# A change to a kernel

A Trainium2 kernel in raw Bass. Each change is traced through the code before it is run; then its result is given, and at the end why.

## The inputs

From the reference program:

~~~python
kernel_name = 'mk_perceiver_d1_seqx_r8_638a38'
~~~

The reference program's inputs, by name, type and shape:

~~~text
x: float32 [128, 32, 256]
ctx_1024: float32 [128, 257, 128]
L0_xattn_Wq: float32 [256, 2048]
L0_xattn_Wk: float32 [128, 2048]
L0_xattn_Wv: float32 [128, 2048]
L0_xattn_Wo: float32 [2048, 256]
L0_xattn_gq: float32 [128]
L0_xattn_gk: float32 [128]
L0_attn_mu_x: float32 [256]
L0_attn_Wx1: float32 [256, 160]
L0_attn_Wx2: float32 [5, 32, 256]
L0_attn_Wr: float32 [256, 128]
L0_attn_Ww1: float32 [256, 64]
L0_attn_Ww2: float32 [64, 128]
L0_attn_bw: float32 [128]
L0_attn_Wk: float32 [256, 128]
L0_attn_Wv: float32 [256, 256]
L0_attn_Wg: float32 [256, 256]
L0_attn_bonus: float32 [32, 4]
L0_attn_gn_w: float32 [8]
L0_attn_gn_b: float32 [8]
L0_attn_Wo: float32 [256, 256]
L0_ffn_w_gate: float32 [1024, 256]
L0_ffn_w_up: float32 [1024, 256]
L0_ffn_w_down: float32 [256, 1024]
~~~

## The kernel

This version passes the check below. Parts that the changes do not touch are left out, as marked.

~~~python
from contextlib import ExitStack
import concourse.bass as bass
from concourse import mybir
F32=mybir.dt.float32; F32R=mybir.dt.float32r; BF16=mybir.dt.bfloat16; I32=mybir.dt.int32
ACT=mybir.ActivationFunctionType; ALU=mybir.AluOpType; AX=mybir.AxisListType
P=128
def new_semaphore(nc, held, name):
    held.append(nc.alloc_semaphore(name))
    return held[-1]
def ge(eng, sem, val):
    if isinstance(val, int) and val <= 0: return
    eng.wait_ge(sem, val)
def wait_apart(eng, mark, const, *waits):
    for sem, val in waits:
# ... lines 15 to 19 left out
def make_identity(eng, ident, sem):
    eng.memset(ident[:, :], 0.0).then_inc(sem, 1)
# ... lines 22 to 28 stand in the diff
    GROUPS = B // 4
    HALF = 4 * P
    CH = N // 2
    with ExitStack() as st:
        sb = lambda n, s, d: st.enter_context(nc.sbuf_tensor(n, s, d))
# ... lines 34 to 40 stand in the diff
        ct_hi = [sb(f"kn_ct_hi{i}", [P, HALF], F32R) for i in range(2)]
        ct_lo = [sb(f"kn_ct_lo{i}", [P, HALF], F32R) for i in range(2)]
        sq = [sb(f"kn_sq{i}", [P, CH], F32) for i in range(2)]
        ssq = [sb(f"kn_ssq{i}", [P, 8 * H], F32) for i in range(2)]
        ms = sb("kn_ms", [P, 8 * H], F32)
        rk = [sb(f"kn_rk{i}", [P, 8 * H], F32) for i in range(2)]
# ... lines 47 to 60 left out
        keys_ready, sq_ready, ssq_ready = sem("keys_ready"), sem("sq_ready"), sem("ssq_ready")
# ... lines 62 to 68 stand in the diff
            sp.dma_start(wk[:, :], wk_dram).then_inc(wk_loaded, 16)
# ... lines 70 to 75 left out
            def store_rk(i, s):
                g = 2 * i + s
                sp.wait_ge(rkt_copied, g + 1)
                for half in range(2):
                    dst = rk_dram[bass.ds(4 * g, 4), :, half * P:(half + 1) * P].rearrange("b h s -> (b h) s")
                    sp.dma_start(dst, rkT[s][4 * half * H:4 * (half + 1) * H, :]).then_inc(rkt_stored[s], 16)
# ... lines 82 to 87 stand in the diff
                    store_rk(i, s)
# ... lines 89 to 92 left out
            sp.wait_ge(step_ready, 4 * GROUPS + 4)
# ... lines 94 to 99 stand in the diff
        def _(pe):
# ... lines 101 to 276 left out
PER = 8
def query_norms(nc, held, x_dram, wq_hi, wq_lo, xT_dram, rq_dram):
    B, SQ, DIM = x_dram.shape
    N = wq_hi.shape[2]
    H = N // P
    PARTS = N // 512
    TILES = B * SQ // P
    x_tok = x_dram.rearrange("b q d -> (b q) d")
    with ExitStack() as st:
        def sb(n, s, d=F32): return st.enter_context(nc.sbuf_tensor("qn_" + n, s, d))
        def pb(n): return st.enter_context(nc.psum_tensor("qn_" + n, [P, 512], F32))
# ... lines 288 to 295 stand in the diff
        qss = [sb(f"qss{n}", [P, H]) for n in range(2)]
        ms = sb("ms", [P, H])
        rq = sb("rq", [P, TILES, H])
# ... lines 299 to 304 left out
        stats_ready, mv_ready, norm_ready, xln_ready = sem("stats_ready"), sem("mv_ready"), sem("norm_ready"), sem("xln_ready")
# ... lines 306 to 334 left out
            def queries(t, c):
                m = PARTS * t + c
                ge(pe, qsq_ready, m - 3)
                r = slice(c * 512, (c + 1) * 512)
                for a in range(2):
                    hi, lo = xT_hi[t % 2][:, a, :], xT_lo[t % 2][:, a, :]
                    pe.matmul(b_q[m % 4][:, :], hi, wq_hi[:, a, r], start=(a == 0), stop=False)
                    pe.matmul(b_q[m % 4][:, :], hi, wq_lo[:, a, r], start=False, stop=False)
                    mm = pe.matmul(b_q[m % 4][:, :], lo, wq_hi[:, a, r], start=False, stop=(a == 1))
                mm.then_inc(q_ready, 1)
# ... lines 345 to 354 left out
        def _(act):
            def normalise(t):
# ... lines 357 to 363 stand in the diff
                ge(act, q_ready, PARTS * (t - 1))
# ... lines 365 to 382 left out
        def _(dve):
            def statistics(t):
                n = t % 2
# ... lines 386 to 393 stand in the diff
                ge(dve, q_ready, PARTS * (t - 1))
# ... lines 395 to 397 left out
            def sums(t, c):
# ... lines 399 to 401 left out
                dve.wait_ge(qsq_ready, m + 1)
# ... lines 403 to 426 stand in the diff
                pool.wait_ge(norm_ready, 3 * t + 2)
                pool.tensor_scalar(shift[n][:, :], mv[n][:, 0:1], rstd[n][:, 0:1], -1.0, ALU.mult, ALU.mult).then_inc(norm_ready, 1)
            def inverse_root(t):
                pool.wait_ge(qss_ready, PARTS * (t + 1))
                ge(pool, rq_ready, 2 * t)
# ... lines 432 to 452 stand in the diff
    QUADS = B // 4
    W = SKV + 1
    SCALE = float(P) ** -0.5
    x_tok = x_dram.rearrange("b q d -> (b q) d")
    x1_tok = x1_dram.rearrange("b q d -> (b q) d")
    with ExitStack() as st:
# ... lines 459 to 477 stand in the diff
# ... lines 478 to 481 left out
# ... lines 482 to 500 stand in the diff
                        if last != "k":
                            pe.wait_ge(act_done, by("act", n - 8))
# ... lines 503 to 510 stand in the diff
                            mm = pe.transpose(b[:, u * P:(u + 1) * P], wq[:, a, h * P:(h + 1) * P], ident[:, :])
# ... lines 512 to 525 left out
# ... lines 526 to 532 stand in the diff
                    mm.then_inc(filled, 1)
            @block.scalar
            def _(act):
                for n, (kind, k) in enumerate(STEPS):
# ... lines 537 to 546 left out
                    if kind == "vo":
                        out = vo_hi[:, 2 * k:2 * k + 2, :].rearrange("p h i -> p (h i)")
# ... lines 549 to 555 stand in the diff
                for n, (kind, k) in enumerate(STEPS):
# ... lines 557 to 572 left out
        xT = [sb(f"xT{n}", [P, 2, 2, TOK], F32R) for n in range(2)]
        rq_rows = [sb(f"rq_rows{n}", [P, 2, 4, 4], F32) for n in range(2)]
        u_hi, u_lo = sb("u_hi", [P, PER, 4, 4 * SQ], F32R), sb("u_lo", [P, PER, 4, 4 * SQ], F32R)
        rows = [sb(f"rows{n}", [P, 2, C], F32) for n in range(4)]
# ... lines 577 to 595 stand in the diff
# ... lines 596 to 598 left out
        rk_loaded, xT_loaded, rq_loaded, ps_stored, ps_loaded, xres_loaded, x1_stored = \
# ... lines 600 to 605 stand in the diff
# ... lines 606 to 611 left out
        def live(b, n=B):
            return not isinstance(b, int) or 0 <= b < n
        def run(engine, slot):
# ... lines 615 to 618 left out
# ... lines 619 to 625 stand in the diff
        def pairs_ahead(b, bb):
            if isinstance(b, int) and not 0 <= b < B - PER:
                return ()
            n = bb % PER
            return (n - 1, n) if n == PER - 1 else (n - 1,) if n else ()
# ... lines 631 to 636 stand in the diff
# ... lines 637 to 643 left out
        def _(sp):
# ... lines 645 to 658 left out
            def load_rq(i, n):
                ge(sp, sc_used, 4 * PER * (i - 1))
                sp.dma_start(rq_rows[n][:, :, :, :].rearrange("p t g b -> p (t g b)"),
                             rq_dram[bass.ds(i, 1), :, :].rearrange("i p n -> p (i n)")).then_inc(rq_loaded[n], 16)
            def store_stray(Q, n):
# ... lines 664 to 671 stand in the diff
                    sp.dma_start(vs_rows[n][w * 64:(w + 1) * 64, 0, :].bitcast(F32),
                                 vs_dram[0, bass.ds(4 * Q, 4), :, :].rearrange("b h d -> (b h) d")).then_inc(ps_loaded[n], 16)
# ... lines 674 to 679 left out
            def slot(b, bb, r):
                if live(b + 2):
# ... lines 682 to 688 stand in the diff
                    if live(i + 2, SBS):
                        load_x(i + 2, bb // PER)
                if bb % 4 == 2 and live(quad(bb, r) - 1, QUADS):
# ... lines 692 to 694 left out
                    ge(sp, x1_ready, Q - 1)
# ... lines 696 to 703 stand in the diff
# ... lines 704 to 720 left out
        def _(pe):
# ... lines 722 to 726 left out
            def queries(bank, n, x, odd):
                for k in range(2):
                    h = 2 * n + k
                    for a in range(2):
                        mm = triple(bank[:, k * TOK:(k + 1) * TOK], (qk_hi[:, a, h, :], qk_lo[:, a, h, :]),
# ... lines 732 to 782 stand in the diff
                if part == 0:
                    pe.wait_ge(olo_ready, 4 * Q + 4)
# ... lines 785 to 787 left out
                if part == 3:
                    pe.wait_ge(ps_loaded[n], 16 * 11 * uses)
# ... lines 790 to 816 stand in the diff
# ... lines 817 to 821 left out
            for k in range(H // 2):
                ge(pe, vslo_ready, k - 1)
                for v in range(2):
# ... lines 825 to 831 stand in the diff
            def queries(bank, odd, n, done):
                act.wait_ge(u_ready, done)
                act.activation(u_pair(u_hi, odd, n), bank[:, :].rearrange("p (h b q) -> p h b q", h=2, b=PER), ACT.Copy).then_inc(uhi_ready, 1)
# ... lines 835 to 864 stand in the diff
                    if c == 0:
# ... lines 866 to 873 stand in the diff
                queries(b_u0[n % 4], 0, n, n + 1)
# ... lines 875 to 883 left out
        def _(dve):
            def queries(bank, odd, n, done):
                dve.wait_ge(uhi_ready, done)
                dve.tensor_tensor(u_pair(u_lo, odd, n), bank[:, :].rearrange("p (h b q) -> p h b q", h=2, b=PER), u_pair(u_hi, odd, n).bitcast(F32),
                                  ALU.subtract).then_inc(ulo_ready, 1)
            def ctx_lo(b, bb):
# ... lines 890 to 906 stand in the diff
                c, q = bb % 4, bb // 4 % 2
                dve.wait_ge(ohi_ready, b + 1)
                if c == 0:
                    ge(dve, out_ready, quad(bb, r) - 1)
                w = slice(c * SQ, (c + 1) * SQ)
# ... lines 912 to 919 stand in the diff
                        dve.wait_ge(out_ready, Q + 1)
# ... lines 921 to 952 stand in the diff
# ... lines 953 to 967 left out
        def _(pool):
# ... lines 969 to 975 left out
            def last_key(b, bb):
                n = bb % 2
                wait_apart(pool, cell(12 + n), const, (sc_ready, 4 * b - 4))
                for w, s in ((cT_hi, stray_hi), (cT_lo, stray_lo)):
# ... lines 980 to 988 stand in the diff
# ... lines 989 to 994 left out
def time_mixing(nc, held, x1_dram, mu_dram, wx1_dram, wx2_dram, wr_dram, ww1_dram, ww2_dram, bw_dram, wk_dram, wv_dram,
                wg_dram, bonus_dram, gw_dram, gb_dram, wo_dram, x2_dram):
    B, SQ, DIM = x1_dram.shape
    NMIX, RLO = wx2_dram.shape[0:2]
    NH, HQK = bonus_dram.shape
    DK, DV, GLO = wr_dram.shape[1], wv_dram.shape[1], ww1_dram.shape[1]
    HV = gw_dram.shape[0]
    ST = HQK * HV
    T = 4
    GROUPS = SQ // T
    TOK = T * B
    ORDER = [1, 0, 2, 3, 4]
    with ExitStack() as st:
        def sb(n, s, d=F32): return st.enter_context(nc.sbuf_tensor("tm_" + n, s, d))
        def pb(n, w=512): return st.enter_context(nc.psum_tensor("tm_" + n, [P, w], F32))
        def sem(n): return new_semaphore(nc, held, "tm_" + n)
        ident = sb("ident", [P, P])
        wx1 = sb("wx1", [P, 2, NMIX * RLO])
        wx2, wx2l = sb("wx2", [P, DIM]), sb("wx2l", [RLO, DIM])
        wr, wk, wv, wg = sb("wr", [P, 2, DK]), sb("wk", [P, 2, DK]), sb("wv", [P, 2, DV]), sb("wg", [P, 2, DV])
        ww1, ww2 = sb("ww1", [P, 2, GLO]), sb("ww2", [GLO + 1, DK])
        wo = sb("wo", [P, 2, DIM])
# ... lines 1017 to 1022 left out
        total, nmean, ssq, rstd, shiftn = (sb(w, [P, T]) for w in ("total", "nmean", "ssq", "rstd", "shiftn"))
        varx = sb("varx", [P, T])
        xT = [sb(f"xT{n}", [P, 2, B + TOK]) for n in range(2)]
# ... lines 1026 to 1030 left out
        rk = [sb(f"rk{n}", [P, T, 2 * DK]) for n in range(2)]
# ... lines 1032 to 1045 left out
        S = pb("S", ST * NH)
# ... lines 1047 to 1049 left out
        sum_ready, nmean_ready, ssq_ready, norm_ready, xn_ready = (sem(n) for n in ("sum_ready", "nmean_ready", "ssq_ready", "norm_ready", "xn_ready"))
# ... lines 1051 to 1062 left out
        def live(j):
            return 0 <= j < GROUPS
# ... lines 1065 to 1195 left out
            def statistics(j):
                n = j % 2
                act.wait_ge(xg_loaded[n], 16 * (j // 2 + 1))
                ge(act, nmean_ready, j)
                for t in range(T):
                    s = act.activation(junk[:, t, :], xg[n][:, t, :], ACT.Copy, accum_out=total[:, t:t + 1])
                s.then_inc(sum_ready, 1)
                act.wait_ge(nmean_ready, j + 1)
                ge(act, norm_ready, 3 * j)
                for t in range(T):
                    s = act.activation(junk[:, t, :], xg[n][:, t, :], ACT.Square, bias=nmean[:, t:t + 1], accum_out=ssq[:, t:t + 1])
                s.then_inc(ssq_ready, 1)
# ... lines 1208 to 1485 left out
    B, SQ, DIM = x2_dram.shape
# ... lines 1487 to 1489 left out
    TILES = SQ
    with ExitStack() as st:
        def sb(n, s, d=F32, stack=st): return stack.enter_context(nc.sbuf_tensor("ff_" + n, s, d))
        def pb(n, w=512, stack=st): return stack.enter_context(nc.psum_tensor("ff_" + n, [P, w], F32))
        def sem(n): return new_semaphore(nc, held, "ff_" + n)
        ident, identb = sb("ident", [P, P]), sb("identb", [P, P], BF16)
# ... lines 1496 to 1579 left out
        stats, mv, rstd = [sb(f"stats{n}", [P, 6]) for n in range(4)], [sb(f"mv{n}", [P, 2]) for n in range(4)], [sb(f"rstd{n}", [P, 2]) for n in range(4)]
        hT = sb("hT", [P, DIM])
        amax, top, inv, s, cg, cu = ([sb(f"{w}{n}", [P, 1]) for n in range(4)] for w in ("amax", "top", "inv", "s", "cg", "cu"))
# ... lines 1583 to 1590 left out
        b_x, b_y, b_g, b_u = pb("b_x"), pb("b_y"), pb("b_g"), pb("b_u")
# ... lines 1592 to 1596 left out
        stats_ready, mv_ready, rstd_ready = sem("stats_ready"), sem("mv_ready"), sem("rstd_ready")
# ... lines 1598 to 1608 left out
        def live(t):
            return not isinstance(t, int) or 0 <= t < TILES
# ... lines 1611 to 1768 left out
            def statistics(t, n):
                dve.wait_ge(x_loaded[n % 4], 16 * ((t - n % 4) // 4 + 1) if isinstance(t, int) else 4 * (t - n % 4) + 16)
                dve.bn_stats(stats[n % 4][:, :], x[n % 4][:, :]).then_inc(stats_ready, 1)
                wait_apart(dve, cell(n % 4), None, (stats_ready, t + 1), (rstd_ready, 2 * (t - 3)))
                dve.bn_aggr(mv[n % 4][:, :], stats[n % 4][:, :]).then_inc(mv_ready, 1)
# ... lines 1774 to 1840 left out
            def inverse_std(t, n):
                wait_apart(pool, cell(4 + n % 4), const, (mv_ready, t + 1), (quant, QN * (t - 4) + 4))
                pool.tensor_scalar(rstd[n % 4][:, 0:1], mv[n % 4][:, 1:2], EPS, None, ALU.add).then_inc(rstd_ready, 1)
                pool.wait_ge(rstd_ready, 2 * t + 1)
                pool.tensor_tensor(rstd[n % 4][:, 1:2], rstd[n % 4][:, 0:1], mhalf[:, :], ALU.pow).then_inc(rstd_ready, 1)
# ... lines 1846 to 1854 left out
def perceiver_layer(nc, x, ctx, wq, wk, wv, wo, gq, gk, mu, wx1, wx2, wr, ww1, ww2, bw, twk, twv, twg, bonus, gn_w, gn_b, two,
                    w_gate, w_up, w_down, hadamard, out):
    B, SQ, DIM = x.shape
    heads = wk.shape[1] // P
    rk = nc.dram_tensor("key_norms", [B, heads, (ctx.shape[1] + 3) // 4 * 4], F32).ap()
    x1 = nc.dram_tensor("x_after_attention", [B, SQ, DIM], F32).ap()
    x2 = nc.dram_tensor("x_after_mixing", [B, SQ, DIM], F32).ap()
    xT = nc.dram_tensor("normed_columns", [B // PER, P, 2, 2, PER * SQ // P, P], F32).ap()
    rq = nc.dram_tensor("query_norms", [B // PER, P, PER * heads // 4], F32).ap()
# ... lines 1864 to 1875 stand in the diff
    held = []
# ... lines 1877 to 1882 left out
def kernel(**inputs):
# ... lines 1884 to 1891 left out
    rows = _np.arange(128)
    shared = rows[:, None] & rows[None, :]
    odd = sum((shared >> bit) & 1 for bit in range(7)) & 1
    arrays["in_hadamard_dram"] = _np.where(odd, -1.0, 1.0).astype(_np.float32)
    for name, a in arrays.items():
        args.append(nc.dram_tensor(name, a.shape, _mybir.dt.from_np(a.dtype), kind="ExternalInput").ap())
# ... lines 1898 to 1901 left out
~~~

## The check

Each version is built for the chip and then run in the instruction-level simulator with its race detector on. The run must end, and the outputs must be finite and agree with the reference within bounds. A version can fail by a data race, a semaphore race, a deadlock, NaN or inf, wrong values, a read of memory that it has not written, or a refusal by the build. The simulator fills memory that was never written with NaN and refuses most reads of bytes that still belong to an earlier tile. The race detector takes semaphore waits and drains, with what follows from them, as order. Queue order serves between TensorE's matmuls and transposes, except in the row-tile case below; on another engine it does not order a compute instruction's write after an earlier compute instruction's read, whatever the distance. It also counts as data races, when nothing orders them, two engines on one PSUM bank and 32-partition quadrant, reads included; two matmuls from different row tiles of one tiling mode into one bank and quadrant; and two Pool instructions in which different Q7 cores both read or both write the same 16 partitions, the cores being counted from each operand's start partition. A wait on an engine's compute instruction covers its earlier compute instructions. Most reads of SBUF or PSUM bytes last written under another tensor's name are refused, padding included.

## Change 1, to the kernel above

~~~diff
--- before.py
+++ after.py
@@ -22,7 +22,7 @@
     eng.wait_ge(sem, 1)
     eng.affine_select(out=ident[:, :], in_=ident[:, :], compare_op=ALU.not_equal, fill=1.0,
                       base=0, pattern=[[-1, P]], channel_multiplier=1).then_inc(sem, 1)
-def key_norms(nc, held, ctx_dram, wk_dram, rk_dram, wq_dram, wq, wq_hi, wq_lo):
+def key_norms(nc, held, ctx_dram, wk_dram, rk_dram, wq_dram, wv_dram, wo_dram, wq, wk, wv, wo, wq_hi, wq_lo):
     B, SKV, C = ctx_dram.shape
     N = wk_dram.shape[1]
     H = N // P
@@ -34,7 +34,6 @@
         pb = lambda n, s, d: st.enter_context(nc.psum_tensor(n, s, d))
         sem = lambda n: new_semaphore(nc, held, n)
         ident = sb("kn_ident", [P, P], F32)
-        wk = sb("kn_wk", [P, N], F32)
         wk_hi = sb("kn_wk_hi", [P, N], F32R)
         wk_lo = sb("kn_wk_lo", [P, N], F32R)
         rows = [sb(f"kn_rows{i}", [P, 8, C], F32) for i in range(2)]
@@ -62,7 +61,7 @@
         ms_ready, rkt_ready, rkt_copied = sem("ms_ready"), sem("rkt_ready"), sem("rkt_copied")
         rkt_stored = [sem(f"rkt_stored{i}") for i in range(2)]
         stray_stored = sem("stray_stored")
-        wq_loaded, wq_split = sem("wq_loaded"), sem("wq_split")
+        wq_loaded, wq_split, wvo_loaded = sem("wq_loaded"), sem("wq_split"), sem("wvo_loaded")
         block = st.enter_context(nc.Block())
         @block.sync
         def _(sp):
@@ -82,6 +81,8 @@
             load_rows(0, 0)
             load_rows(0, 1)
             sp.dma_start(wq[:, :, :], wq_dram.rearrange("(a p) n -> p a n", p=P)).then_inc(wq_loaded, 16)
+            sp.dma_start(wv[:, :], wv_dram).then_inc(wvo_loaded, 16)
+            sp.dma_start(wo[:, :, :], wo_dram.rearrange("(h p) n -> p h n", p=P)).then_inc(wvo_loaded, 16)
             with sp.Fori(0, GROUPS // 2 - 1) as i:
                 for s in range(2):
                     load_rows(i + 1, s)
@@ -94,6 +95,7 @@
             sp.dma_start(rk_dram[:, :, 2 * P:2 * P + 1], rk[0][0:B, 0:H].rearrange("p (h o) -> p h o", o=1),
                          allow_slow_non_contiguous=True).then_inc(stray_stored, 16)
             sp.wait_ge(stray_stored, 16)
+            sp.wait_ge(wvo_loaded, 32)
             for s in range(2):
                 sp.wait_ge(rkt_stored[s], 16 * 2 * (GROUPS // 2))
         @block.tensor
@@ -288,8 +290,8 @@
         def sem(n): return new_semaphore(nc, held, "qn_" + n)
         ident, mhalf = sb("ident", [P, P]), sb("mhalf", [P, H])
         x = [sb(f"x{n}", [P, DIM]) for n in range(4)]
-        stats, mv = [sb(f"stats{n}", [P, 6]) for n in range(2)], [sb(f"mv{n}", [P, 2]) for n in range(2)]
-        varx, rstd, shift = ([sb(f"{w}{n}", [P, 1]) for n in range(2)] for w in ("varx", "rstd", "shift"))
+        stats, mv = [sb(f"stats{n}", [P, 6]) for n in range(2)], [sb(f"mv{n}", [P, 2]) for n in range(4)]
+        varx, rstd, shift = ([sb(f"{w}{n}", [P, 1]) for n in range(4)] for w in ("varx", "rstd", "shift"))
         xln = [sb(f"xln{n}", [P, DIM]) for n in range(2)]
         xT_hi, xT_lo = ([sb(f"xT_{w}{n}", [P, 2, P], F32R) for n in range(2)] for w in ("hi", "lo"))
         qsq = [sb(f"qsq{n}", [P, 512]) for n in range(4)]
@@ -357,7 +359,7 @@
                 n = t % 2
                 act.wait_ge(norm_ready, 3 * (t + 1))
                 ge(act, x_turned, t - 1)
-                act.activation(xln[n][:, :], x[t % 4][:, :], ACT.Identity, bias=shift[n][:, 0:1], scale=rstd[n][:, 0:1]).then_inc(xln_ready, 1)
+                act.activation(xln[n][:, :], x[t % 4][:, :], ACT.Identity, bias=shift[t % 4][:, 0:1], scale=rstd[t % 4][:, 0:1]).then_inc(xln_ready, 1)
             def x_hi(t):
                 n = t % 2
                 act.wait_ge(x_turned, t + 1)
@@ -386,8 +388,8 @@
                 dve.wait_ge(x_loaded[t % 4], 16 * (t // 4 + 1))
                 dve.bn_stats(stats[n][:, :], x[t % 4][:, :]).then_inc(stats_ready, 1)
                 dve.wait_ge(stats_ready, t + 1)
-                ge(dve, norm_ready, 3 * (t - 1))
-                dve.bn_aggr(mv[n][:, :], stats[n][:, :]).then_inc(mv_ready, 1)
+                ge(dve, norm_ready, 3 * (t - 3))
+                dve.bn_aggr(mv[t % 4][:, :], stats[n][:, :]).then_inc(mv_ready, 1)
             def x_lo(t):
                 n = t % 2
                 dve.wait_ge(xhi_ready, t + 1)
@@ -403,24 +405,24 @@
                 dve.tensor_reduce(qss[t % 2][:, 4 * c:4 * c + 4], qsq[m % 4][:, :].rearrange("p (h d) -> p h d", d=P), AX.X, ALU.add)\
                     .then_inc(qss_ready, 1)
             dve.memset(mhalf[:, :], -0.5).then_inc(const_ready, 1)
-            statistics(0)
-            statistics(1)
+            for t in range(3):
+                statistics(t)
             x_lo(0)
             for t in range(TILES):
                 for c in range(PARTS):
                     sums(t, c)
                     if c == 0 and t + 1 < TILES:
                         x_lo(t + 1)
-                    if c == 1 and t + 2 < TILES:
-                        statistics(t + 2)
+                    if c == 1 and t + 3 < TILES:
+                        statistics(t + 3)
         @block.gpsimd
         def _(pool):
             make_identity(pool, ident, ident_ready)
             pool.wait_ge(const_ready, 1)
             def inverse_std(t):
-                n = t % 2
+                n = t % 4
                 pool.wait_ge(mv_ready, t + 1)
-                ge(pool, xln_ready, t - 1)
+                ge(pool, xln_ready, t - 3)
                 pool.tensor_scalar(varx[n][:, :], mv[n][:, 1:2], 1e-5, None, ALU.add).then_inc(norm_ready, 1)
                 pool.wait_ge(norm_ready, 3 * t + 1)
                 pool.tensor_tensor(rstd[n][:, :], varx[n][:, :], mhalf[:, 0:1], ALU.pow).then_inc(norm_ready, 1)
@@ -432,21 +434,21 @@
                 pool.tensor_scalar(ms[:, :], qss[t % 2][:, :], 1.0 / P, 1e-5, ALU.mult, ALU.add).then_inc(rq_ready, 1)
                 pool.wait_ge(rq_ready, 2 * t + 1)
                 pool.tensor_tensor(rq[:, t, :], ms[:, :], mhalf[:, :], ALU.pow).then_inc(rq_ready, 1)
-            inverse_std(0)
-            inverse_std(1)
+            for t in range(3):
+                inverse_std(t)
             for t in range(TILES):
-                if t + 2 < TILES:
-                    inverse_std(t + 2)
+                if t + 3 < TILES:
+                    inverse_std(t + 3)
                 inverse_root(t)
             pool.wait_ge(rq_ready, 2 * TILES)
             for b in range(4):
                 for h in range(4):
                     src = rq[b * SQ:(b + 1) * SQ, :, :].rearrange("p t (g h) -> p t g h", h=4)[:, :, :, h]
                     pool.tensor_copy(rq_rows[h * SQ:(h + 1) * SQ, :, :, b], src).then_inc(rows_ready, 1)
-def cross_attention(nc, held, x_dram, ctx_dram, wq_dram, wk_dram, wv_dram, wo_dram, gq_dram, gk_dram, rk_dram, xT_dram, rq_dram, vs_dram, ps_dram, x1_dram):
+def cross_attention(nc, held, x_dram, ctx_dram, wq, wk, wv, wo, qk_hi, qk_lo, vo_hi, vo_lo, gq_dram, gk_dram, rk_dram, xT_dram, rq_dram, vs_dram, ps_dram, x1_dram, weights, ident):
     B, SQ, DIM = x_dram.shape
     SKV, C = ctx_dram.shape[1:]
-    N = wq_dram.shape[1]
+    N = wk.shape[1]
     H = N // P
     SBS = B // PER
     TOK = PER * SQ
@@ -459,19 +461,13 @@
         def sb(n, s, d, stack=st): return stack.enter_context(nc.sbuf_tensor("ca_" + n, s, d))
         def pb(n, s, d, stack=st): return stack.enter_context(nc.psum_tensor("ca_" + n, s, d))
         def sem(n): return new_semaphore(nc, held, "ca_" + n)
-        ident = sb("ident", [P, P], F32)
-        qk_hi, qk_lo = sb("qk_hi", [P, 2, H, P], F32R), sb("qk_lo", [P, 2, H, P], F32R)
-        vo_hi, vo_lo = sb("vo_hi", [P, H, DIM], F32R), sb("vo_lo", [P, H, DIM], F32R)
-        with ExitStack() as sw:
-            wq = sb("wq", [P, 2, N], F32, sw)
-            wk, wv = sb("wk", [P, N], F32, sw), sb("wv", [P, N], F32, sw)
-            wo = sb("wo", [P, H, DIM], F32, sw)
+        with weights as sw:
             wqT = sb("wqT", [P, H, 2 * P], F32, sw)
             wkT, wvT = sb("wkT", [P, H, P], F32, sw), sb("wvT", [P, H, P], F32, sw)
             gq, gk, gain = sb("gq", [P, 1], F32, sw), sb("gk", [P, 1], F32, sw), sb("gain", [P, 1], F32, sw)
             bank = [pb(f"wbank{n}", [P, 512], F32, sw) for n in range(8)]
             ident_ready = sem("ident_ready")
-            q_loaded, kv_loaded, o_loaded = sem("q_loaded"), sem("kv_loaded"), sem("o_loaded")
+            gains_loaded = sem("gains_loaded")
             filled, act_done, dve_done = sem("filled"), sem("act_done"), sem("dve_done")
             gain_ready = sem("gain_ready")
             STEPS = [("q", n) for n in range(8)] + [("k", n) for n in range(4)] + [("v", n) for n in range(4)] \
@@ -482,19 +478,14 @@
             block = sw.enter_context(nc.Block())
             @block.sync
             def _(sp):
-                sp.dma_start(wq[:, :, :], wq_dram.rearrange("(a p) n -> p a n", p=P)).then_inc(q_loaded, 16)
-                sp.dma_start(wk[:, :], wk_dram).then_inc(kv_loaded, 16)
-                sp.dma_start(wv[:, :], wv_dram).then_inc(kv_loaded, 16)
-                sp.dma_start(gq[:, :], gq_dram.rearrange("(p a) -> p a", a=1)).then_inc(kv_loaded, 16)
-                sp.dma_start(gk[:, :], gk_dram.rearrange("(p a) -> p a", a=1)).then_inc(kv_loaded, 16)
-                sp.dma_start(wo[:, :, :], wo_dram.rearrange("(h p) n -> p h n", p=P)).then_inc(o_loaded, 16)
+                sp.dma_start(gq[:, :], gq_dram.rearrange("(p a) -> p a", a=1)).then_inc(gains_loaded, 16)
+                sp.dma_start(gk[:, :], gk_dram.rearrange("(p a) -> p a", a=1)).then_inc(gains_loaded, 16)
             @block.gpsimd
             def _(pool):
                 make_identity(pool, ident, ident_ready)
             @block.tensor
             def _(pe):
                 pe.wait_ge(ident_ready, 2)
-                pe.wait_ge(q_loaded, 16)
                 for n, (kind, k) in enumerate(STEPS):
                     if n >= 8:
                         last = STEPS[n - 8][0]
@@ -503,8 +494,6 @@
                         if last in ("k", "qk", "vo"):
                             pe.wait_ge(dve_done, by("dve", n - 8))
                     b = bank[n % 8]
-                    if n == 8:
-                        pe.wait_ge(kv_loaded, 64)
                     if kind == "q":
                         for u in range(4):
                             h, a = 2 * k + u // 2, u % 2
@@ -526,7 +515,6 @@
                     if kind == "vo":
                         if k == 0:
                             pe.wait_ge(act_done, by("act", 15))
-                            pe.wait_ge(o_loaded, 16)
                         for u in range(2):
                             h = 2 * k + u
                             mm = pe.matmul(b[:, u * DIM:(u + 1) * DIM], wvT[:, h, :], wo[:, h, :], start=True, stop=True)
@@ -549,7 +537,7 @@
                     act.activation(out, b[:, :], ACT.Copy).then_inc(act_done, 1)
             @block.vector
             def _(dve):
-                dve.wait_ge(kv_loaded, 64)
+                dve.wait_ge(gains_loaded, 32)
                 dve.scalar_tensor_tensor(out=gain[:, :], in0=gq[:, :], scalar=SCALE, in1=gk[:, :],
                                          op0=ALU.mult, op1=ALU.mult).then_inc(gain_ready, 1)
                 dve.wait_ge(gain_ready, 1)
@@ -577,19 +565,20 @@
         row_hi, row_lo = ([sb(f"row_{w}{n}", [P, 2, C], F32R) for n in range(4)] for w in ("hi", "lo"))
         rk = [sb(f"rk{n}", [P, 4, SKV], F32) for n in range(2)]
         cT_hi, cT_lo = ([sb(f"cT_{w}{n}", [P, W], F32R) for n in range(2)] for w in ("hi", "lo"))
-        sc = [sb(f"sc{n}", [P, 4, SKV], F32) for n in range(2)]
+        sc = [sb(f"sc{n}", [P, 4, SKV], F32) for n in range(4)]
         top, low, den, rden = ([sb(f"{w}{n}", [P, 4], F32) for n in range(2)] for w in ("top", "low", "den", "rden"))
         pT_hi, pT_lo = sb("pT_hi", [P, 2, 512], F32R), sb("pT_lo", [P, 2, 512], F32R)
-        ps_hi, ps_lo = ([sb(f"ps_{w}{n}", [4, 512], F32R) for n in range(2)] for w in ("hi", "lo"))
+        pl = [sb(f"pl{n}", [P, 4, 4], F32) for n in range(2)]
+        ps_hi, ps_lo = ([sb(f"ps_{w}{n}", [16, P], F32R) for n in range(2)] for w in ("hi", "lo"))
         ps_diag = [sb(f"ps_diag{n}", [P, P], F32R) for n in range(2)]
         vs_rows = [sb(f"vs_rows{n}", [P, 2, DIM], F32R) for n in range(2)]
         oT_hi, oT_lo = ([sb(f"oT_{w}{n}", [P, H, P], F32R) for n in range(2)] for w in ("hi", "lo"))
         xres = [sb(f"xres{n}", [P, DIM], F32) for n in range(2)]
         x1 = [sb(f"x1_{n}", [P, DIM], F32) for n in range(2)]
         b_sc = [pb(f"b_sc{n}", [P, 512], F32) for n in range(2)]
-        b_last, b_out = pb("b_last", [P, 512], F32), pb("b_out", [P, 512], F32)
+        b_u, b_out = pb("b_u", [P, 512], F32), pb("b_out", [P, 512], F32)
         b_p = [pb(f"b_p{n}", [P, 512], F32) for n in range(2)]
-        b_cols, b_val = pb("b_cols", [P, 512], F32), pb("b_val", [P, 512], F32)
+        b_ctx, b_val = pb("b_ctx", [P, 512], F32), pb("b_val", [P, 512], F32)
         b_u0 = [b_sc[0], b_sc[1], b_val, b_out]
         stray_loaded, stray_turned, stray_split = sem("stray_loaded"), sem("stray_turned"), sem("stray_split")
         const_ready, diag_ready = sem("const_ready"), sem("diag_ready")
@@ -600,6 +589,7 @@
             ([sem(f"{w}{n}") for n in range(2)] for w in ("rk_loaded", "xT_loaded", "rq_loaded", "ps_stored", "ps_loaded", "xres_loaded", "x1_stored"))
         u_ready, uhi_ready, ulo_ready = sem("u_ready"), sem("uhi_ready"), sem("ulo_ready")
         c_turned, chi_ready, clo_ready, cs_ready = sem("c_turned"), sem("chi_ready"), sem("clo_ready"), sem("cs_ready")
+        pl_ready, pl_turned = sem("pl_ready"), sem("pl_turned")
         sc_ready, sc_used, low_ready, exp_ready = sem("sc_ready"), sem("sc_used"), sem("low_ready"), sem("exp_ready")
         rden_ready, norm_ready, split_ready = sem("rden_ready"), sem("norm_ready"), sem("split_ready")
         p_turned, phi_ready, plo_ready, pshi_ready, pslo_ready = (sem(n) for n in ("p_turned", "phi_ready", "plo_ready", "pshi_ready", "pslo_ready"))
@@ -619,7 +609,7 @@
             with engine.Fori(1, ROUNDS - 1) as r:
                 body(r)
             body(ROUNDS - 1)
-            for b in range(B, B + 10):
+            for b in range(B, B + 11):
                 slot(b, b - B, ROUNDS)
         def quad(bb, r):
             return 4 * r + bb // 4
@@ -631,6 +621,10 @@
         def pairs_before(b, bb):
             n = b + PER - (bb % PER != 0)
             return min(n, B) if isinstance(b, int) else n
+        def next_odd(bb):
+            return 1 - bb // PER % 2
+        def pair_bank(n):
+            return b_ctx if n == PER - 1 else b_u
         def u_pair(w, odd, n):
             half = slice(n % 2 * 2 * SQ, (n % 2 + 1) * 2 * SQ)
             cells = w[:, n // 2 * 2:n // 2 * 2 + 2, :, half].rearrange("p r c x -> p (r c) x") if odd else w[:, :, n // 2, half]
@@ -664,8 +658,7 @@
                 sp.wait_ge(pshi_ready, Q + 1)
                 sp.wait_ge(pslo_ready, Q + 1)
                 for w, tile in enumerate((ps_hi[n], ps_lo[n])):
-                    sp.dma_start(ps_dram[bass.ds(Q, 1), w, :, :, :].rearrange("o c g x -> g (o c) x"),
-                                 tile[:, :].rearrange("g (c x) -> g c x", c=4).bitcast(F32)).then_inc(ps_stored[n], 16)
+                    sp.dma_start(ps_dram[bass.ds(Q, 1), w, :, :, :].rearrange("o c g x -> (o c g) x"), tile[:, :].bitcast(F32)).then_inc(ps_stored[n], 16)
             def load_stray(Q, n, done):
                 ge(sp, out_ready, Q - 1)
                 for w in range(2):
@@ -682,7 +675,7 @@
                     load_rows(b + 2, (bb + 2) % 4)
                 if live(b + 1):
                     load_rk(b + 1, (bb + 1) % 2)
-                if bb % PER == 1 and live(b):
+                if bb % PER == 3 and live(b):
                     i = 2 * r + bb // PER
                     if live(i + 1, SBS):
                         load_rq(i + 1, 1 - bb // PER)
@@ -696,8 +689,8 @@
                     sp.dma_start(xres[n][:, :], x_tok[bass.ds(Q * P, P), :]).then_inc(xres_loaded[n], 16)
                 if bb % 4 == 3 and live(quad(bb, r) - 1, QUADS):
                     load_stray(quad(bb, r) - 1, (bb // 4 + 1) % 2, 32 * (2 * r + (bb // 4 - 1) // 2 + 1))
-                if bb % 4 == 3 and live(quad(bb, r) - 2, QUADS):
-                    Q, n = quad(bb, r) - 2, bb // 4 % 2
+                if bb % 4 == 0 and live(quad(bb, r) - 3, QUADS):
+                    Q, n = quad(bb, r) - 3, (bb // 4 + 1) % 2
                     sp.wait_ge(x1_ready, Q + 1)
                     sp.dma_start(x1_tok[bass.ds(Q * P, P), :], x1[n][:, :]).then_inc(x1_stored[n], 16)
             sp.dma_start(stray[0:B, :], ctx_dram[:, 2 * P, :]).then_inc(stray_loaded, 16)
@@ -732,51 +725,52 @@
                                     (x_columns(x, 0, a, odd), x_columns(x, 1, a, odd)), a == 0, a == 1)
                 mm.then_inc(u_ready, 1)
             def queries_ahead(b, bb, r, n):
-                odd = 1 - bb // PER
+                odd = next_odd(bb)
                 if n == 0:
                     pe.wait_ge(xT_loaded[odd], 16 * (r + bb // PER + 1))
-                pe.wait_ge(clo_ready, b + 2)
                 if n == PER - 1:
-                    pe.wait_ge(ulo_ready, b + PER)
-                queries(b_cols, n, xT[odd], odd)
-            def turn_ctx(b, bb):
+                    pe.wait_ge(clo_ready, b + 2)
+                else:
+                    pe.wait_ge(ulo_ready, pairs_before(b, bb))
+                queries(pair_bank(n), n, xT[odd], odd)
+            def turn_ctx(b, bb, Q):
                 n = bb % 4
                 pe.wait_ge(rows_loaded[n], 16 * ((b - n) // 4 + 1) if isinstance(b, int) else 4 * (b - n) + 16)
                 ge(pe, clo_ready, b)
-                ge(pe, ulo_ready, pairs_before(b - 1, bb - 1) if not isinstance(b, int) or b > 0 else 0)
+                if bb % PER == 1:
+                    pe.wait_ge(ulo_ready, pairs_before(b - 1, bb - 1))
+                if bb % 4 == 3 and Q is not None:
+                    pe.wait_ge(pslo_ready, Q + 1)
                 for a in range(2):
-                    mm = pe.transpose(b_cols[:, a * P:(a + 1) * P], rows[n][:, a, :], ident[:, :])
+                    mm = pe.transpose(b_ctx[:, a * P:(a + 1) * P], rows[n][:, a, :], ident[:, :])
                 mm.then_inc(c_turned, 1)
+            def turn_last(Q, n):
+                pe.wait_ge(pl_ready, 4 * Q + 4)
+                pe.transpose(b_ctx[0:16, 2 * P:3 * P], pl[n][:, :, :].rearrange("p c g -> p (c g)"), ident[:, :]).then_inc(pl_turned, 1)
             def scores(b, bb, g):
                 n = bb % 2
                 if g == 0:
                     pe.wait_ge(chi_ready, b + 1)
                     pe.wait_ge(clo_ready, b + 1)
                     pe.wait_ge(cs_ready, 2 * b + 2)
-                    if bb % PER == 0:
-                        pe.wait_ge(uhi_ready, b + PER)
-                        pe.wait_ge(ulo_ready, b + PER)
+                if bb % PER == 0:
+                    pe.wait_ge(ulo_ready, b + 2 * g + 2)
                 ge(pe, sc_used, 4 * b + g - 1)
                 triple(b_sc[g % 2][:, 0:W], (u_batch(u_hi, bb, g), u_batch(u_lo, bb, g)), (cT_hi[n][:, :], cT_lo[n][:, :])).then_inc(sc_ready, 1)
             def turn_p(b, bb):
                 pe.wait_ge(norm_ready, b + 1)
-                s = sc[bb % 2]
+                s = sc[bb % 4]
                 for k in range(2):
                     ge(pe, plo_ready, 2 * b + k - 1)
                     for g in range(4):
                         mm = pe.transpose(b_p[k][:, g * P:(g + 1) * P], s[:, g, k * P:(k + 1) * P], ident[:, :])
                     mm.then_inc(p_turned, 1)
-                c = bb % 4
-                if c == 0:
-                    ge(pe, pslo_ready, b // 4 if isinstance(b, int) else quad(bb, turn_p.r))
-                pe.transpose(b_last[0:4, c * P:(c + 1) * P], s[:, :, 2 * P], ident[:, :]).then_inc(p_turned, 1)
             def values(b, bb):
                 n = bb % 4
                 pe.wait_ge(split_ready, 2 * b + 2)
-                pe.wait_ge(phi_ready, 2 * b + 2)
-                pe.wait_ge(plo_ready, 2 * b + 2)
                 ge(pe, olo_ready, b)
                 for k in range(2):
+                    pe.wait_ge(plo_ready, 2 * b + k + 1)
                     mm = triple(b_val[:, :], (row_hi[n][:, k, :], row_lo[n][:, k, :]), (pT_hi[:, k, :], pT_lo[:, k, :]), k == 0, k == 1)
                 mm.then_inc(val_ready, 1)
             def outputs(Q, n, part, uses):
@@ -790,27 +784,28 @@
                     pe.matmul(b_out[:, 0:DIM], ps_diag[n][:, :], vs_rows[n][:, 0, :], start=False, stop=False)
                     pe.matmul(b_out[:, 0:DIM], ps_diag[n][0:64, :], vs_rows[n][0:64, 1, :], start=False, stop=True).then_inc(out_ready, 1)
             def slot(b, bb, r):
-                Q = quad(bb - 6, r)
-                turn_p.r = r
-                if live(b + 1):
-                    turn_ctx(b + 1, bb + 1)
+                if live(b):
+                    scores(b, bb, 0)
+                    scores(b, bb, 1)
                 if live(b - 2):
                     turn_p(b - 2, bb - 2)
                 if live(b):
-                    scores(b, bb, 0)
-                    scores(b, bb, 1)
+                    scores(b, bb, 2)
+                    scores(b, bb, 3)
+                if live(b + 1):
+                    Q = quad(bb - 6, r)
+                    turn_ctx(b + 1, bb + 1, Q if live(Q, QUADS) else None)
+                if bb % 4 == 1:
+                    Q = quad(bb - 5, r)
+                    if live(Q, QUADS):
+                        turn_last(Q, (bb - 5) // 4 % 2)
+                Q = quad(bb - 6, r)
                 if live(Q, QUADS):
                     outputs(Q, (bb - 6) // 4 % 2, (bb - 6) % 4, 2 * r + (bb - 6) // 8 + 1)
-                if live(b):
-                    scores(b, bb, 2)
-                    scores(b, bb, 3)
-                ahead = pairs_ahead(b, bb)
-                if ahead:
-                    queries_ahead(b, bb, r, ahead[0])
                 if live(b - 2):
                     values(b - 2, bb - 2)
-                if ahead[1:]:
-                    queries_ahead(b, bb, r, ahead[1])
+                for n in pairs_ahead(b, bb):
+                    queries_ahead(b, bb, r, n)
             pe.wait_ge(stray_loaded, 16)
             pe.transpose(b_out[:, 0:B], stray[0:B, :], ident[0:B, 0:B]).then_inc(stray_turned, 1)
             pe.wait_ge(xT_loaded[0], 16)
@@ -825,7 +820,8 @@
                     mm = triple(b_p[k % 2][:, v * DIM:(v + 1) * DIM], (stray_hi[:, :], stray_lo[:, :]), (vo_hi[:, 2 * k + v, :], vo_lo[:, 2 * k + v, :]))
                 mm.then_inc(vs_ready, 1)
             pe.wait_ge(vslo_ready, H // 2)
-            turn_ctx(0, 0)
+            turn_ctx(0, 0, None)
+            pe.wait_ge(ulo_ready, H // 2)
             run(pe, slot)
         @block.scalar
         def _(act):
@@ -835,30 +831,29 @@
             def ctx_hi(b, bb):
                 act.wait_ge(c_turned, b + 1)
                 ge(act, sc_ready, 4 * b - 4)
-                act.activation(cT_hi[bb % 2][:, 0:2 * P], b_cols[:, 0:2 * P], ACT.Copy).then_inc(chi_ready, 1)
+                act.activation(cT_hi[bb % 2][:, 0:2 * P], b_ctx[:, 0:2 * P], ACT.Copy).then_inc(chi_ready, 1)
             def slot(b, bb, r):
+                for k, n in enumerate(pairs_ahead(b - 1, bb - 1)):
+                    queries(pair_bank(n), next_odd(bb - 1), n, b - 1 + PER + k)
                 if live(b - 2):
                     ge(act, val_ready, b - 2)
                     for k in range(2):
-                        act.wait_ge(p_turned, 3 * (b - 2) + k + 1)
+                        act.wait_ge(p_turned, 2 * (b - 2) + k + 1)
                         act.activation(pT_hi[:, k, :], b_p[k][:, :], ACT.Copy).then_inc(phi_ready, 1)
                 if live(b + 1):
                     ctx_hi(b + 1, bb + 1)
-                if live(b - 2) and (bb - 2) % 4 == 3:
-                    Q, n = quad(bb - 2, r), (bb - 2) // 4 % 2
-                    act.wait_ge(p_turned, 3 * (b - 2) + 3)
-                    ge(act, ps_stored[n], 32 * (2 * r + (bb - 2) // 8))
-                    act.activation(ps_hi[n][:, :], b_last[0:4, :], ACT.Copy).then_inc(pshi_ready, 1)
+                if bb % 4 == 1:
+                    Q, n = quad(bb - 5, r), (bb - 5) // 4 % 2
+                    if live(Q, QUADS):
+                        act.wait_ge(pl_turned, Q + 1)
+                        ge(act, ps_stored[n], 32 * (2 * r + (bb - 5) // 8))
+                        act.activation(ps_hi[n][:, :], b_ctx[0:16, 2 * P:3 * P], ACT.Copy).then_inc(pshi_ready, 1)
                 if live(b):
                     act.wait_ge(low_ready, b + 1)
                     n = bb % 2
                     for g in range(4):
-                        act.activation(sc[n][:, g, :], sc[n][:, g, :], ACT.Exp, bias=low[n][:, g:g + 1], scale=1.0,
+                        act.activation(sc[bb % 4][:, g, :], sc[bb % 4][:, g, :], ACT.Exp, bias=low[n][:, g:g + 1], scale=1.0,
                                        accum_out=den[n][:, g:g + 1]).then_inc(exp_ready, 1)
-                ahead = pairs_ahead(b, bb)
-                if ahead:
-                    act.wait_ge(sc_ready, 4 * b + 4)
-                    queries(b_cols, 1 - bb // PER, ahead[0], b + PER)
                 if live(b - 2):
                     c, q = (bb - 2) % 4, (bb - 2) // 4 % 2
                     act.wait_ge(val_ready, b - 1)
@@ -866,8 +861,6 @@
                         ge(act, out_ready, quad(bb - 2, r) - 1)
                     act.activation(oT_hi[q][:, :, c * SQ:(c + 1) * SQ], b_val[:, :].rearrange("p (h q) -> p h q", q=SQ), ACT.Copy)\
                         .then_inc(ohi_ready, 1)
-                if ahead[1:]:
-                    queries(b_cols, 1 - bb // PER, ahead[1], b + PER + 1)
             act.wait_ge(stray_turned, 1)
             act.activation(stray_hi[:, :], b_out[:, 0:B], ACT.Copy).then_inc(stray_split, 1)
             for n in range(H // 2):
@@ -890,17 +883,17 @@
                 n = bb % 2
                 dve.wait_ge(chi_ready, b + 1)
                 ge(dve, sc_ready, 4 * b - 4)
-                dve.tensor_tensor(cT_lo[n][:, 0:2 * P], b_cols[:, 0:2 * P], cT_hi[n][:, 0:2 * P].bitcast(F32), ALU.subtract)\
+                dve.tensor_tensor(cT_lo[n][:, 0:2 * P], b_ctx[:, 0:2 * P], cT_hi[n][:, 0:2 * P].bitcast(F32), ALU.subtract)\
                     .then_inc(clo_ready, 1)
             def scaled(b, bb, r, g):
                 n, i = bb % 2, bb // PER % 2
                 waits = [(sc_ready, 4 * b + g + 1)]
                 if g == 0:
-                    waits += [(rk_loaded[n], 64 * ((b - n) // 2 + 1) if isinstance(b, int) else 32 * (b - n) + 64), (p_turned, 3 * b - 3)]
+                    waits += [(rk_loaded[n], 64 * ((b - n) // 2 + 1) if isinstance(b, int) else 32 * (b - n) + 64), (p_turned, 2 * b - 6)]
                 if g == 0 and bb % PER == 0:
                     waits += [(rq_loaded[i], 16 * (r + 1))]
                 wait_apart(dve, cell(g + 4 * (bb % 2)), None, *waits)
-                dve.tensor_tensor_reduce(sc[n][:, g, :], b_sc[g % 2][:, 0:SKV], rk[n][:, g, :],
+                dve.tensor_tensor_reduce(sc[bb % 4][:, g, :], b_sc[g % 2][:, 0:SKV], rk[n][:, g, :],
                                          rq_rows[i][:, bb % PER // 4, g, bb % 4:bb % 4 + 1], -3.0e38, ALU.mult, ALU.max,
                                          top[n][:, g:g + 1]).then_inc(sc_used, 1)
             def out_lo(b, bb, r):
@@ -912,8 +905,9 @@
                 dve.tensor_tensor(oT_lo[q][:, :, w], b_val[:, :].rearrange("p (h q) -> p h q", q=SQ), oT_hi[q][:, :, w].bitcast(F32), ALU.subtract)\
                     .then_inc(olo_ready, 1)
             def slot(b, bb, r):
-                if live(b - 3):
-                    out_lo(b - 3, bb - 3, r)
+                def queries_lo():
+                    for k, n in enumerate(pairs_ahead(b - 1, bb - 1)):
+                        queries(pair_bank(n), next_odd(bb - 1), n, b - 1 + PER + k)
                 if (bb - 10) % 4 == 0:
                     Q, n = quad(bb - 10, r), (bb - 10) // 4 % 2
                     if live(Q, QUADS):
@@ -921,32 +915,40 @@
                         dve.wait_ge(xres_loaded[n], 16 * (2 * r + (bb - 10) // 8 + 1))
                         ge(dve, x1_stored[n], 16 * (2 * r + (bb - 10) // 8))
                         dve.tensor_tensor(x1[n][:, :], b_out[:, 0:DIM], xres[n][:, :], ALU.add).then_inc(x1_ready, 1)
-                if live(b - 1):
-                    m = (bb - 1) % 2
-                    dve.wait_ge(exp_ready, 4 * b)
-                    ge(dve, norm_ready, b - 2)
-                    dve.reciprocal(rden[m][:, :], den[m][:, :]).then_inc(rden_ready, 1)
                 if live(b):
                     scaled(b, bb, r, 0)
                     scaled(b, bb, r, 1)
+                if bb % PER == 0:
+                    queries_lo()
+                if live(b):
+                    scaled(b, bb, r, 2)
+                    scaled(b, bb, r, 3)
+                    dve.wait_ge(sc_used, 4 * b + 4)
+                    dve.tensor_scalar(low[bb % 2][:, :], top[bb % 2][:, :], -1.0, None, ALU.mult).then_inc(low_ready, 1)
                 if live(b - 2):
                     ge(dve, val_ready, b - 2)
                     for k in range(2):
                         dve.wait_ge(phi_ready, 2 * (b - 2) + k + 1)
                         dve.tensor_tensor(pT_lo[:, k, :], b_p[k][:, :], pT_hi[:, k, :].bitcast(F32), ALU.subtract).then_inc(plo_ready, 1)
+                if bb % PER:
+                    queries_lo()
+                Q = quad(bb - 5, r)
+                last = bb % 4 == 1 and live(Q, QUADS)
+                if last:
+                    dve.wait_ge(pshi_ready, Q + 1)
                 if live(b + 1):
                     ctx_lo(b + 1, bb + 1)
+                if last:
+                    n = (bb - 5) // 4 % 2
+                    ge(dve, ps_stored[n], 32 * (2 * r + (bb - 5) // 8))
+                    dve.tensor_tensor(ps_lo[n][:, :], b_ctx[0:16, 2 * P:3 * P], ps_hi[n][:, :].bitcast(F32), ALU.subtract).then_inc(pslo_ready, 1)
                 if live(b):
-                    scaled(b, bb, r, 2)
-                    scaled(b, bb, r, 3)
-                    dve.wait_ge(sc_used, 4 * b + 4)
-                    dve.tensor_scalar(low[bb % 2][:, :], top[bb % 2][:, :], -1.0, None, ALU.mult).then_inc(low_ready, 1)
-                if live(b - 2) and (bb - 2) % 4 == 3:
-                    Q, n = quad(bb - 2, r), (bb - 2) // 4 % 2
-                    dve.wait_ge(pshi_ready, Q + 1)
-                    dve.tensor_tensor(ps_lo[n][:, :], b_last[0:4, :], ps_hi[n][:, :].bitcast(F32), ALU.subtract).then_inc(pslo_ready, 1)
-                for k, n in enumerate(pairs_ahead(b, bb)):
-                    queries(b_cols, 1 - bb // PER, n, b + PER + k)
+                    m = bb % 2
+                    dve.wait_ge(exp_ready, 4 * b + 4)
+                    ge(dve, norm_ready, b - 1)
+                    dve.reciprocal(rden[m][:, :], den[m][:, :]).then_inc(rden_ready, 1)
+                if live(b - 2):
+                    out_lo(b - 2, bb - 2, r)
             for w in ps_diag:
                 dve.memset(w[:, :].bitcast(F32), 0.0).then_inc(diag_ready, 1)
             for w in (cT_hi, cT_lo):
@@ -980,9 +982,14 @@
                     pool.tensor_copy(w[n][:, 2 * P:2 * P + 1], s[:, bass.ds(b, 1)].bitcast(F32)).then_inc(cs_ready, 1)
             def slot(b, bb, r):
                 if live(b - 1):
-                    m = (bb - 1) % 2
+                    m, c, n = (bb - 1) % 2, (bb - 1) % 4, (bb - 1) // 4 % 2
+                    probs = sc[c]
+                    if c == 0:
+                        ge(pool, pl_turned, quad(bb - 1, r) - 1)
                     pool.wait_ge(rden_ready, b)
-                    pool.tensor_tensor(sc[m][:, :, :], sc[m][:, :, :], rden[m][:, :].unsqueeze(2).broadcast_to((P, 4, SKV)), ALU.mult)\
+                    pool.tensor_tensor(pl[n][:, c, :], probs[:, :, 2 * P], rden[m][:, :], ALU.mult).then_inc(pl_ready, 1)
+                    pool.wait_ge(pl_ready, b)
+                    pool.tensor_tensor(probs[:, :, :], probs[:, :, :], rden[m][:, :].unsqueeze(2).broadcast_to((P, 4, SKV)), ALU.mult)\
                         .then_inc(norm_ready, 1)
                 if live(b + 1):
                     last_key(b + 1, bb + 1)
@@ -1864,12 +1871,20 @@
     vs = nc.dram_tensor("last_values", [2, B, heads, DIM], F32).ap()
     ps = nc.dram_tensor("last_weights", [B // 4, 2, 4, heads // 4, 4 * SQ], F32).ap()
     held = []
+    N = wk.shape[1]
     with ExitStack() as st:
-        wq_raw = st.enter_context(nc.sbuf_tensor("wq_raw", [P, 2, wq.shape[1]], F32))
-        wq_hi, wq_lo = (st.enter_context(nc.sbuf_tensor(n, [P, 2, wq.shape[1]], F32R)) for n in ("wq_hi", "wq_lo"))
-        key_norms(nc, held, ctx, wk, rk, wq, wq_raw, wq_hi, wq_lo)
-        query_norms(nc, held, x, wq_hi, wq_lo, xT, rq)
-    cross_attention(nc, held, x, ctx, wq, wk, wv, wo, gq, gk, rk, xT, rq, vs, ps, x1)
+        qk_hi, qk_lo = (st.enter_context(nc.sbuf_tensor(n, [P, 2, heads, P], F32R)) for n in ("qk_hi", "qk_lo"))
+        vo_hi, vo_lo = (st.enter_context(nc.sbuf_tensor(n, [P, heads, DIM], F32R)) for n in ("vo_hi", "vo_lo"))
+        ident = st.enter_context(nc.sbuf_tensor("ca_ident", [P, P], F32))
+        weights = ExitStack()
+        wq_raw = weights.enter_context(nc.sbuf_tensor("wq_raw", [P, 2, N], F32))
+        wk_raw, wv_raw = (weights.enter_context(nc.sbuf_tensor(n, [P, N], F32)) for n in ("wk_raw", "wv_raw"))
+        wo_raw = weights.enter_context(nc.sbuf_tensor("wo_raw", [P, heads, DIM], F32))
+        with ExitStack() as sq:
+            wq_hi, wq_lo = (sq.enter_context(nc.sbuf_tensor(n, [P, 2, N], F32R)) for n in ("wq_hi", "wq_lo"))
+            key_norms(nc, held, ctx, wk, rk, wq, wv, wo, wq_raw, wk_raw, wv_raw, wo_raw, wq_hi, wq_lo)
+            query_norms(nc, held, x, wq_hi, wq_lo, xT, rq)
+        cross_attention(nc, held, x, ctx, wq_raw, wk_raw, wv_raw, wo_raw, qk_hi, qk_lo, vo_hi, vo_lo, gq, gk, rk, xT, rq, vs, ps, x1, weights, ident)
     nc.all_engine_barrier()
     nc.clear_and_free_semaphores(held)
     nc.all_engine_barrier()
~~~

### Trace

1. Hunks in order.
- `key_norms` takes `wv_dram`, `wo_dram` and tensors `wk`, `wv`, `wo`; its own `kn_wk` goes; `wvo_loaded` is added, with two loads and a wait for 32.
- `query_norms`: `mv`, `varx`, `rstd`, `shift` go from 2 to 4 slots; statistics run three tiles ahead.
- `cross_attention`: weights arrive already in SBUF; `q_loaded`, `kv_loaded`, `o_loaded` become `gains_loaded`.
- Main loop: `sc` goes to 4 slots; `pl` is new; `ps_hi`/`ps_lo` become [16, P]; bank `b_last` goes; `b_cols` splits into `b_u` and `b_ctx`; semaphores `pl_ready`, `pl_turned` are new.
- PE, ACT, DVE, Pool and SP slots are reordered; the drain has 11 slots.
- `perceiver_layer` allocates the persistent weights in nested stacks.

2. Do the arguments match? The call passes `ctx, wk, rk, wq, wv, wo, wq_raw, wk_raw, wv_raw, wo_raw, wq_hi, wq_lo`, in the signature's order. The `cross_attention` call also matches, ending in `weights, ident`. `with weights as sw` closes the raw weights after the block that reads them. `sq` closes before `cross_attention` allocates `wqT`, so the nesting is last in, first out.

3. Space: the steps imply H = 16, so N = 2048 with DIM = 256. In `key_norms` the resident part is 32 + 32 + 0.5 + 48 + 32 = 144.5 KiB, and the visible local tensors add about 45 KiB. The Trainium skill's SBUF page gives about 208 KiB usable. Some local tensors are left out, but the margin is well above 5 KiB.

4. Who writes the raw weights before their readers? `wv` and `wo` are loaded under those names, and `sp.wait_ge(wvo_loaded, 32)` takes both full increments before the SP stream of that block ends. `wq` and `wk` keep `wq_loaded` and `wk_loaded`. The removed waits in `cross_attention` covered only loads that have moved. `gq` and `gk` are held by `dve.wait_ge(gains_loaded, 32)`, two loads of 16.

5. `query_norms`: does `bn_aggr(t)` overwrite `mv[t % 4]` too early? `ge(dve, norm_ready, 3 * (t - 3))` means `inverse_std(t-4)` is complete; t = 4 waits for 3. For `rstd` and `shift`, `ge(pool, xln_ready, t - 3)` covers `normalise(t-4)`. For `stats[t % 2]`, the wait `stats_ready >= t` in the previous call covers `bn_aggr(t-2)`, which was issued before that `bn_stats`. Pool reaches `inverse_std(t+3)` before `inverse_root(t)`, but its `mv` needs `sums(t, 1)` and earlier roots, not `inverse_root(t)`. No cycle appears.

6. Pairs ahead: PE at b = 1 makes pair 0, and `u_ready` becomes 9. ACT at slot 2 waits `b - 1 + PER + k` = 9. At b = 7 pairs 6 and 7 give 15 and 16, and slot 8 waits for those. The wait on `u_ready` also covers the scores of b-1, issued earlier on PE, so the dropped `sc_ready` wait is implied. In slot 16, `next_odd(-1)` = 0, agreeing with PE's `next_odd(15)` = 0. Scores at b = 8 wait 10, 12, 14, 16; DVE produces 15 and 16 between `scaled(1)` and `scaled(2)`, so no deadlock follows.

7. `b_u`: at b = 2 PE waits `ulo_ready >= pairs_before` = 9, so pair 0 has been read. At b = 7 it waits for 14. That bank closes. Pair 7 into `b_ctx` at b = 7 waits `clo_ready >= 9`, which is `ctx_lo(8)`; `turn_ctx(9)` in slot 8 waits `ulo_ready >= 16`. That also closes.

8. `b_ctx` has a third user: `turn_last` writes `b_ctx[0:16, 2 * P:3 * P]`. Take PE slot b = 5, Q = quad(0) = 0. The order is scores, `turn_p(3)`, then `turn_ctx(6, 6, None)`: its Q is quad(-1) = -1, not live. It waits `clo_ready >= 6`, writes `b_ctx[:, 0:256]` and increments `c_turned` to 7. Immediately afterwards comes `turn_last(0, 0)`, whose only wait is `pe.wait_ge(pl_ready, 4 * Q + 4)`, that is 4.

9. Who reads `b_ctx` at that moment? ACT in slot 5 runs `ctx_hi(6)`: `act.wait_ge(c_turned, 7)`, and `ge(act, sc_ready, 20)`, then an activation from `b_ctx[:, 0:2 * P]`, partitions 0 to 127. Both waits are satisfied by PE instructions ahead of `turn_last`. The question is whether anything puts that read before or after the transpose.

10. Before it: `pl_ready` = 4 comes from Pool for batch 3, behind `rden_ready >= 4`, the reciprocal of batch 3, at the end of DVE slot 3. Ahead of that on DVE stands `ctx_lo(4)`, implying `chi_ready` of only 5. PE's strongest knowledge is `clo_ready >= 6`, hence `chi_ready` 6. The read in question makes it 7, which PE first awaits in `scores(6, 6, 0)`, next slot.

11. After it: `ctx_hi(6)` would need `pl_turned`, but ACT awaits `pl_turned` only afterwards, for `ps_hi`. So the ACT read and the PE write are unordered on one bank and quadrant 0 (partitions 0–15 and 0–31). The Trainium skill's PSUM page says a PE write against a ScalarE read on one bank and quadrant collides even at disjoint columns, and guarding must be by bank and quadrant, not by address. Different columns therefore do not help.

12. DVE beside it: at bb % 4 == 1 it does `dve.wait_ge(pshi_ready, Q + 1)` before `ctx_lo`, so DVE's read is after `turn_last`. The guard `bb % 4 == 3 ... pslo_ready` protects the next `turn_ctx` (slot 6 awaits `pslo_ready` 1). Only the ACT `ctx_hi` read lacks a partner wait.

13. Remaining places. `sc[bb % 4]`: `scaled` waits `p_turned >= 2b - 6`, which is both parts of `turn_p(b-4)`. `rden[m]` waits `norm_ready >= b - 1`, covering batch b-2. `pl` reuse has the `pl_turned` wait. The `ps` layout `(o c g)` agrees with `p (c g)`. Cycle check of slot 5: DVE waits on `pshi`, on ACT, on `turn_last`, on `pl` of batch 3, all earlier work. No hang.

14. Weighing: the build and the early phases look sound. The first fault met would be at b = 5, where `turn_last` and `ctx_hi(6)` meet in `b_ctx` without order, on every schedule as far as happens-before goes. Numbers would probably still be right, but the race detector is expected to report a PSUM bank conflict.

Verdict before the run: it fails with a data race (chance of passing: 7 in 100).

### Result

The version failed with a data race.

~~~text
PsumBankConflict: PSUM bank conflict (core 0): Activation READ(ca_b_ctx) and the earlier PE WRITE(ca_b_ctx) both use PSUM bank 6, partitions 0-31, and nothing orders them: the earlier instruction is PE instruction #4650 and engine Activation is only synchronized with PE instructions through #4649.
Prior Instruction I-6924 :  PE Matmult wait:S[ca_pl_ready]>=4 out=[dt.float32@ca_b_ctx_set+256:[[512, 16], [1, 128]]] in=[dt.float32@ca_ident_set:[[128, 128], [1, 128]], dt.float32@ca_pl0_set:[[16, 128], [1, 16]]] start_tensor_calc=True stop_tensor_calc=True is_transpose=True tile_size=(128, 32) tile_position=(0, 0)  update:S[ca_pl_turned]++1
Current Instruction I-10481 : ACT Activation wait:S[ca_sc_ready]>=20 out=[dt.float32r@ca_cT_hi0_set:[[258, 128], [1, 256]]] in=[dt.float32@ca_b_ctx_set:[[512, 128], [1, 256]], 0, 1, 0] func=ActivationFunctionType.Copy  update:S[ca_chi_ready]++1
~~~

## Trying a fix

Steps 8 to 11 found this: I-6924, PE #4650, is `turn_last(0, 0)`; I-10481 is `ctx_hi(6)`, ordered only through `turn_ctx(6)`, likely #4649. `turn_last` needs `chi_ready` 7, that is `b + 2`, capped at B where the drain has no `ctx_hi(b + 1)`.

~~~diff
--- before.py
+++ after.py
@@ -745,5 +745,6 @@
                     mm = pe.transpose(b_ctx[:, a * P:(a + 1) * P], rows[n][:, a, :], ident[:, :])
                 mm.then_inc(c_turned, 1)
-            def turn_last(Q, n):
+            def turn_last(Q, n, turned):
+                pe.wait_ge(chi_ready, turned)
                 pe.wait_ge(pl_ready, 4 * Q + 4)
                 pe.transpose(b_ctx[0:16, 2 * P:3 * P], pl[n][:, :, :].rearrange("p c g -> p (c g)"), ident[:, :]).then_inc(pl_turned, 1)
@@ -799,5 +800,5 @@
                     Q = quad(bb - 5, r)
                     if live(Q, QUADS):
-                        turn_last(Q, (bb - 5) // 4 % 2)
+                        turn_last(Q, (bb - 5) // 4 % 2, min(b + 2, B) if isinstance(b, int) else b + 2)
                 Q = quad(bb - 6, r)
                 if live(Q, QUADS):
~~~

The ACT read of columns 0 to 255 now precedes the transpose, and DVE's read already follows through `pshi_ready`. `ctx_hi(b + 1)` stands ahead of ACT's wait on `pl_turned` and needs only earlier PE work, so no cycle appears. The last quad runs at b = B + 1, where the cap B is reached. The main risk is a second fault in the reordered slots or left-out lines; the printed bank and slot counts close. Chance of passing: 83 in 100.

The patched version passed the check.

The run confirms that the added wait closes the race and that no other fault shows; it was not on a chip. The patch cures the fault. It gives up one overlap: PE now pauses for `ctx_hi(b + 1)` before `turn_last` and what follows. Issuing `turn_last` ahead of `turn_ctx`, with the bank's reader waits above both, should also serve: `c_turned` would then be raised after both writes. "needs only earlier PE work" is too narrow: ACT also stands behind the previous slot's `low_ready` wait, on DVE.

## Why change 1 failed

The check's bank and quadrant rule decides the case: a PE write and an ACT read there need an order. The Trainium skill's PSUM page says the same, disjoint columns included. Before the change the transpose of the last weights had a bank of its own, `b_last`, so it never met `ctx_hi`. A chip can be harmed too: colliding accesses raise `PSUM_COLLISION` and mostly give the reader wrong data.

The trace in hindsight. Steps 8 to 11 decided it; the order of step 12 on DVE holds through `pshi_ready`. In steps 5, 6, 7 and 13 the counts come out as written. One sentence of step 4 is too strong: the removed PE wait for `kv_loaded` 64 counted the loads of `gq` and `gk` too, and those stay in `cross_attention`. DVE still awaits them through `gains_loaded` 32, so the step's conclusion stands. Step 3 rested partly on left-out tensors; the version ran in the simulator, so the build accepted the space. The patched version leaves the `sc`, `rden`, `b_u` and query-norm orders of steps 5 to 7 and 13 as they were and passes, which settles those doubts for the check.

To carry over. When a change places a second PE result in a PSUM bank and quadrant that ScalarE or VectorE reads, check for each reader of the first result that its waits, directly or through other waits, put it after the second write, or that the write waits for that reader; separate columns give no protection within a quadrant.
